# A change to a kernel

A Trainium2 kernel in raw Bass. Each change is traced through the code before it is run; then its result is given, and at the end why.

## The inputs

From the reference program:

~~~python
kernel_name = 'mk_adj_resnorm_d1_adj_r2_b3974e'
_drawn_inputs = setup_inputs
def setup_inputs(seed: int=0):
    np.random.seed(seed)
    _w = jnp.asarray
    def _rec_inputs():
        import jax
        import jax.numpy as jnp
        _gk = jax.random.key(seed)
        x = -0.0002928 + 1 * jax.random.normal(jax.random.fold_in(_gk, 1), (2048, 512), jnp.float32)
        _w = (1.0 + jnp.arange(2048, dtype=jnp.float32)) ** (-0.5)
        _w = _w / _w.mean()
        _pij = jnp.clip(0.00195312 * _w[:, None] * _w[None, :], 0.0, 1.0)
        _a = jax.random.uniform(jax.random.fold_in(_gk, 2), (2048, 2048)) < _pij
        _af = _a.astype(jnp.float32)
        adj = _af
        return (x, adj)
    x, adj = _rec_inputs()
    def _L0_gnn_setup():
        import jax, jax.numpy as jnp
        import numpy as np
        N = 2048
        D_IN = 512
        H = 16
        DH = D_IN // H
        ALPHA = 0.2
        MASK_VAL = -65500.0
        key = jax.random.key(seed)
        ks = jax.random.split(key, 7)
        x = jax.random.normal(ks[0], (N, D_IN), dtype=jnp.float32)
        adj = jax.random.randint(ks[1], (N, N), 0, 2).astype(jnp.float32)
        s = 1.0 / np.sqrt(D_IN)
        W_seq = jax.random.normal(ks[2], (D_IN, D_IN), dtype=jnp.float32) * s
        a1 = jax.random.normal(ks[3], (DH,), dtype=jnp.float32) / np.sqrt(DH)
        a2 = jax.random.normal(ks[4], (DH,), dtype=jnp.float32) / np.sqrt(DH)
        W_out = jax.random.normal(ks[5], (D_IN, D_IN), dtype=jnp.float32) * s
        b_out = jax.random.normal(ks[6], (D_IN,), dtype=jnp.float32) * 0.01
        return {'x': x, 'adj': adj, 'W_seq': W_seq, 'a1': a1, 'a2': a2, 'W_out': W_out, 'b_out': b_out}
    _L0_gnn_all = _L0_gnn_setup()
    _L0_gnn_in = {k: v for k, v in _L0_gnn_all.items() if k in ('W_seq', 'a1', 'a2', 'W_out', 'b_out')}
    del _L0_gnn_all
    return {'x': x, 'adj': adj, 'L0_gnn_W_seq': _L0_gnn_in['W_seq'], 'L0_gnn_a1': _L0_gnn_in['a1'], 'L0_gnn_a2': _L0_gnn_in['a2'], 'L0_gnn_W_out': _L0_gnn_in['W_out'], 'L0_gnn_b_out': _L0_gnn_in['b_out']}
def setup_inputs(seed=0):
    import zlib
    import numpy as np
    out = dict(_drawn_inputs(seed))
    spreads = {}
    factors = {'L0_gnn_b_out': 7.183}
    for name, (base, spread) in spreads.items():
        noise = np.random.default_rng([zlib.crc32(name.encode()), seed]).standard_normal(out[name].shape)
        drawn = base * np.exp(spread * noise) if base else spread * noise
        out[name] = jnp.asarray(drawn.astype(out[name].dtype))
    for name, factor in factors.items():
        out[name] = (out[name] * factor).astype(out[name].dtype)
    return out
~~~

## The kernel

This version passes the check below. Parts that the changes do not touch are left out, as marked.

~~~python
from contextlib import ExitStack
import concourse.bass as bass
from concourse import mybir
F32 = mybir.dt.float32
F16 = mybir.dt.float16
U32 = mybir.dt.uint32
I8 = mybir.dt.int8
F8 = mybir.dt.float8e4
ALU = mybir.AluOpType
ACT = mybir.ActivationFunctionType
AX = mybir.AxisListType
P = 128
N, D, H, DH = 2048, 512, 16, 32
NT = N // P
KT = D // P
SLOPE = 0.2
EPS = 1e-5
HW = DH + 1
VW = 2 * HW
LO = (2.0 ** 11, 1.0)
TOP = 2.0 ** 13
TINY = 2.0 ** -100
EXPONENT = 0x7F800000
EDGE = 56.0
RING = NT
GRP = 4
GROUPS = H // GRP
ITB = 3
BANKS = -(-NT // ITB)
FULL = NT // ITB * ITB
BY_PE, BY_VECTOR = (1, 3), (0, 2)
XS, STAGE, TURNED = 6, 4, 4
FIVE, SIX, SEVEN = (1, 4, 7, 10, 13), (1, 4, 6, 9, 11, 14), (1, 3, 6, 8, 10, 12, 14)
DVE_TILES = ((1, 3, 4, 6, 7, 8, 13), SIX, SEVEN, SEVEN, SIX, SIX, SIX, FIVE, SIX, SIX, SIX, FIVE, SIX, SEVEN, SEVEN, FIVE)
MID, MID_AT = (0,) + (2,) * (H - 1), 7
ROUNDS = (4, 4, 4, 4, 4, 4, 4, 4, 4, 4, 4, 4, 5, 5, 6, 0)
SPLITS = ((1, 2, 3), (4,), (5,), (6,), (7,), (8,), (9,), (10,), (11,), (12,), (13,), (14,), (15,), (), (), ())
PARTS = (slice(0, 4), slice(4, NT))
EARLY = 9
FIRST, SECOND, WHOLE = slice(0, N // 2), slice(N // 2, N), slice(0, N)
DVE_EARLY = {9: (1,), 10: (3, 4), 11: (6,), 12: (7,), 13: (8,)}
ACT_EARLY = {10: 0, 11: 2, 13: 5}
AND_EARLY = {11: (0,), 12: (1,), 13: (2,), 14: (3, 4, 5)}
SUMS_AT = (None, 1) + (4,) * (H - 2)
VALUES_AT = ((2, 7, 10),) + ((1,),) * (H - 1)
HIGH_AT = ((5, 10, 12),) + ((6,),) * (H - 1)
LOW_AT = ((6, 9, 12),) + ((9,),) * (H - 1)
BEHIND_AT = (None, range(2, NT)) + (range(6, NT),) * (H - 3) + ((5, 6, 8, 9),)
FINISH_AT = (11, 12, 13)
THREE_AT = (9, 11, 12)
LAST = 4
def round_range(h):
    first = sum(ROUNDS[:h])
    return range(first, first + ROUNDS[h])
def dve_count(h, jt):
    return sum(len(DVE_TILES[k]) for k in range(h)) + sum(j in DVE_TILES[h] for j in range(jt + 1))
def act_count(h, jt):
    return NT * h + jt + 1 - dve_count(h, jt)
def gat_kernel(nc, x, adj, W_seq, a1, a2, W_out, b_out, out):
    with ExitStack() as ctx:
        def sb(name, shape, dt):
            return ctx.enter_context(nc.sbuf_tensor(name, shape, dt))
        def sem(name):
            return ctx.enter_context(nc.semaphore(name))
        adj8 = sb("adj8", [P, NT, N], I8)
        Vp = sb("Vp", [P, H, NT, 2, VW], F16)
        acc = sb("acc", [P, NT, H * HW], F32)
        abc = sb("abc", [P, 2, N], F32)
        tring = sb("tring", [P, RING, N], I8)
        low = sb("low", [P, NT, VW], F32)
        cab = sb("cab", [P, GRP, NT, VW], F32)
# ... lines 72 to 81 left out
        WC = half + H
        flat = Vp[:].rearrange("p h t s c -> p (h t s c)")
        HV = NT * 2 * VW
        stage = flat[:, 0:2 * STAGE * N].bitcast(F32).rearrange("p (r n) -> p r n", r=STAGE)
        pairs = flat[:, 8 * HV:8 * HV + TURNED * NT // 2 * P].rearrange("p (r q i) -> p r q i", r=TURNED, q=NT // 2)
        Wx = flat[:, 12 * HV:].bitcast(F32)[:, 0:2 * KT * WC].rearrange("p (k s c) -> p k s c", k=KT, s=2)
        early = flat[:, 14 * HV + 256:15 * HV].bitcast(F32)
        nbs = early[:, 0:NT * H].rearrange("p (t h) -> p t h", t=NT)
# ... lines 90 to 100 left out
        E = spare[:, 512:1024].rearrange("p (t s h) -> p t s h", t=NT, s=2)
        row0 = spare[:, 2048:2048 + N]
        WT = spare[:, 1024:1024 + 2 * D].rearrange("p (k n) -> p k n", k=2)
        a12 = adj8[:, 0, 0:8 * DH].bitcast(F32)
        wtmp = [acc[:, (2 + r) * KT:(3 + r) * KT, 0:D].rearrange("p k (h d) -> p k h d", h=H) for r in range(2)]
        Wo_sb = abc[:, 0, :].rearrange("p (k n) -> p k n", k=KT)
        free = flat.bitcast(F32)
        def pair(k):
            return free[:, 2 * k * D:2 * (k + 1) * D].rearrange("p (r n) -> p r n", r=2)
        xr, hT, zt, et, yt, ot = (pair(k) for k in range(6))
        HID = 4
# ... lines 112 to 120 left out
        sums = ctx.enter_context(nc.psum_tensor("sums", [P, BANKS, 512], F32))
        bank = [sums[:, k, :] for k in range(BANKS)]
        bank += [ctx.enter_context(nc.psum_tensor(f"bank{k}", [P, 512], F32))[:] for k in range(BANKS, 8)]
        row0_bank = (bank[6], bank[7], bank[6], bank[7])
        Mps = bank[6][:, 2 * P:2 * P + 2 * H]
        scratch = nc.dram_tensor("a_rows", [H, N], F32, kind="Internal")
# ... lines 127 to 134 left out
        x_turned, x_copied, seq_made, ab_copied, seq_copied = (
            sem(s) for s in ("x_turned", "x_copied", "seq_made", "ab_copied", "seq_copied"))
        adj_cast, noedge_set, adj_fixed = (sem(s) for s in ("adj_cast", "noedge_set", "adj_fixed"))
        adj_turned = [sem(f"adj_turned{r}") for r in range(TURNED)]
        adj_ready, adj_ready_act, nbs_made = sem("adj_ready"), sem("adj_ready_act"), sem("nbs_made")
        u_first, above_first, t_first = sem("u_first"), sem("above_first"), sem("t_first")
        a_turned, a_copied, row0_spread, row0_copied = (sem(s) for s in ("a_turned", "a_copied", "row0_spread", "row0_copied"))
        a_stored, most_ready = [sem(f"a_stored{t}") for t in range(4)], sem("most_ready")
        ones_set, mx_part, mx_ready, mx_turned, mcol_ready, mx_spread, Mb_ready = (
# ... lines 144 to 148 left out
        above, u_ready, t_ready, t_free = sem("above"), sem("u_ready"), sem("t_ready"), sem("t_free")
        bank0_done, low_copied, joined = sem("bank0_done"), sem("low_copied"), sem("joined")
        adj_done, adj_copied, fin_step = sem("adj_done"), sem("adj_copied"), sem("fin_step")
# ... lines 152 to 162 left out
        adj_n = adj.rearrange("(q p s) n -> q s p n", p=P, s=2)
        def x_t(t):
            return x_n[t // 2, t % 2]
        def turned_pairs(it):
            return pairs[:, it % TURNED].bitcast(I8).rearrange("p q (i s) -> p q s i", s=2)
        def wa_bank(n):
            return bank[6 + n][:, 0:2 * H].rearrange("p (r h) -> p r h", r=2)
        def column_parts(i, q):
            if i < NT - 1:
                return ((slice(0, D), bank[q]),)
            return (slice(0, D // 2), bank[q][:, 0:D // 2]), (slice(D // 2, D), bank[2][:, 0:D // 2])
        def slot(jt):
            return tring[:, jt, :]
        def wait_turned(eng, it):
            eng.wait_ge(adj_turned[it % TURNED], 16 * (it // TURNED + 1))
        def mask_columns(h, jt):
            return SECOND if h == 0 and jt < EARLY else WHOLE
        def slot_free(eng, h, jt):
            if h > 0:
                eng.wait_ge(t_free, NT * (h - 1) + jt + 1)
            else:
                wait_turned(eng, jt)
        def projected(t, columns):
            return sums[:, 2 + 2 * (t % 2):4 + 2 * (t % 2), columns]
        def row(h):
            return abc[:, h % 2, :] if h > 0 else row0
        def row_loaded(eng, h):
            if h == 0:
                eng.wait_ge(row0_copied, 4)
            else:
                eng.wait_ge(abc_loaded[h % 2], 16 * ((h + 1) // 2))
        def load_a(eng, r, a):
            eng.dma_start(a_row[:, r, :].rearrange("p (q d) -> p q d", d=DH),
                          a.rearrange("(o q d) -> o q d", o=1, q=1).to_broadcast([1, P // DH, DH])).then_inc(a12_loaded, 16)
        def load_w(eng, k):
            eng.dma_start(Wx[:, k, :, 0:half], W_seq[k * P:(k + 1) * P, :].rearrange("p (s c) -> p s c", s=2)).then_inc(w_loaded[k], 16)
        @block.sync
        def _(sp):
            def load_x(t):
                if t >= XS:
                    sp.wait_ge(x_turned, t - XS + 1)
                sp.dma_start(xs[:, t % XS, :], x_t(t)).then_inc(x_loaded[t % XS], 16)
            def load_adj(t):
                if t >= STAGE:
                    sp.wait_ge(adj_cast, t - STAGE + 1)
                sp.dma_start(stage[:, t % STAGE, :], adj_n[t // 2, t % 2]).then_inc(adj_loaded[t % STAGE], 16)
            load_a(sp, 0, a1)
            load_x(0)
# ... lines 211 to 214 left out
            def turn_adj(it):
                sp.wait_ge(adj_fixed, it + 1)
                if it >= TURNED:
                    sp.wait_ge(adj_ready, it - TURNED + 1)
                sp.dma_start(pairs[:, it % TURNED], tring[:, it, :].bitcast(F16), transpose=True).then_inc(adj_turned[it % TURNED], 16)
            for t in range(NT):
                load_adj(t)
                if t >= STAGE:
# ... lines 223 to 225 left out
            for t in range(NT - STAGE, NT):
                turn_adj(t)
            sp.wait_ge(a_copied, 1)
            for t in range(4):
                sp.dma_start(scratch.rearrange("h (g t n) -> t h g n", g=4, t=4)[t],
                             aT[2 * H * t:2 * H * t + H, :].rearrange("p (g n) -> p g n", g=4)).then_inc(a_stored[t], 16)
            for t in range(4):
                sp.wait_ge(a_stored[t], 16)
            for h in range(1, H):
                if h == 1:
# ... lines 236 to 258 left out
        def _(pe):
            def warm(n, into=bank[2]):
                for _ in range(n):
                    pe.matmul(into[:, 0:2 * P], ones16[:, 0:P], ones16, start=True, stop=True)
            def turn_x(t):
                r = t % 2
                pe.wait_ge(x_loaded[t % XS], 16 * (t // XS + 1))
                if t >= 2:
                    pe.wait_ge(x_copied, t - 1)
                for k in range(KT):
                    mm = pe.transpose(bank[r][:, k * P:(k + 1) * P], xs[:, t % XS, k * P:(k + 1) * P], idf)
                mm.then_inc(x_turned, 1)
# ... lines 271 to 285 left out
            def turn_w(n):
                k = BY_PE[n]
                pe.wait_ge(w_loaded[k], 16)
                for j in range(KT):
                    mm = pe.transpose(bank[6 + n][:, j * P:(j + 1) * P], Wx[:, k, j // 2, j % 2 * P:(j % 2 + 1) * P], idf)
                mm.then_inc(w_turned, 1)
            def w_times_a(n):
                pe.wait_ge(w_copied, n + 1)
                for j in range(KT):
                    mm = pe.matmul(wa_bank(n)[:, :, j * H // KT:(j + 1) * H // KT], WT[:, n, j * P:(j + 1) * P], a_block, start=True, stop=True)
                mm.then_inc(wa_made, 1)
            def spread_row0(c, tiles):
                pe.wait_ge(ab_copied, tiles[-1] + 1)
                if c >= 2:
                    pe.wait_ge(row0_copied, c - 1)
                for t in tiles:
                    mm = pe.transpose(row0_bank[c][:, t % 4 * P:(t % 4 + 1) * P], ab[:, t, 0:1].to_broadcast([P, P]), idf)
                    if t % 4 == 3:
                        mm.then_inc(row0_spread, 1)
# ... lines 305 to 348 left out
            def mask_products(h, jt, tiles):
                for it in tiles:
                    b, c = it // ITB, it % ITB
                    mm = pe.matmul(bank[b][:, c * 2 * VW:(c + 1) * 2 * VW],
                                   slot(jt)[:, it * P:(it + 1) * P].bitcast(F8), Vp[:, h, jt, :, :],
                                   start=(jt == 0 and c == 0), stop=(jt == NT - 1), skip_group_check=True)
                return mm
            def adj_products(s):
                it, g = s % NT, s // NT
                pe.wait_ge(v_ready, GRP * (g + 1) + 1)
                if s == 0:
                    pe.wait_ge(Mb_ready, 1)
# ... lines 361 to 363 left out
                    pe.wait_ge(adj_copied, s - 1)
                for jt in range(NT):
                    for part in range(2):
                        mm = pe.matmul(bank[6 + s % 2][:, 0:GRP * HW], adj8[:, jt, it * P:(it + 1) * P].bitcast(F8),
                                       Vp[:, GRP * g:GRP * (g + 1), jt, part, HW:VW],
                                       start=(jt == 0 and part == 0), stop=(jt == NT - 1 and part == 1))
                mm.then_inc(adj_done, 1)
            for h in range(H):
                pe.wait_ge(v_ready, h + 2 if h > 0 else 1)
                if h > 0:
                    pe.wait_ge(joined, h)
                if h == 0:
                    pe.wait_ge(Mb_ready, 1)
                    for jt in range(EARLY):
                        if jt == PARTS[1].start:
                            pe.wait_ge(v_ready, 2)
                        pe.wait_ge(t_first, jt + 1)
                        mask_products(h, jt, range(NT // 2))
                for jt in range(NT if h < H - 1 else NT - LAST):
                    pe.wait_ge(t_ready, NT * h + jt + 1)
                    mask_products(h, jt, range(NT // 2 if h == 0 and jt < EARLY else 0, NT)).then_inc(t_free, 1)
                    if h == 0 and EARLY // 2 <= jt < NT - 1:
                        warm(3, bank[6])
# ... lines 387 to 389 left out
                if h == H - 1:
                    for b in range(BANKS):
                        for jt in range(NT - LAST, NT):
                            if b == 0:
                                pe.wait_ge(t_ready, NT * h + jt + 1)
                            mm = mask_products(h, jt, range(b * ITB, min((b + 1) * ITB, NT)))
                        if b == 0:
# ... lines 397 to 424 left out
        def _(act):
# ... lines 426 to 428 left out
            def copy_x(t):
                r = t % 2
                act.wait_ge(x_turned, t + 1)
                if t >= 2:
                    act.wait_ge(seq_made, t - 1)
                act.copy(xT[:, r, :], bank[r]).then_inc(x_copied, 1)
            def copy_w(n):
                act.wait_ge(w_turned, n + 1)
                act.copy(WT[:, n, :], bank[6 + n]).then_inc(w_copied, 1)
            def cast_adj(it):
                r = it % 2
                act.wait_ge(adj_loaded[it % STAGE], 16 * (it // STAGE + 1))
                if it >= 2:
                    act.wait_ge(noedge_set, it - 1)
                act.activation(tring[:, it, :], stage[:, it % STAGE, :], ACT.Copy, scale=EDGE,
                               accum_out=deg[:, r:r + 1]).then_inc(adj_cast, 1)
            def copy_adj(it):
                wait_turned(act, it)
                act.copy(adj8[:].rearrange("p (q s) n -> p q s n", s=2)[:, :, :, it * P:(it + 1) * P], turned_pairs(it)).then_inc(adj_ready_act, 1)
            def copy_ab(t):
                act.wait_ge(seq_made, t + 1)
                act.copy(ab[:, t, :].rearrange("p (s h) -> p s h", s=2), projected(t, slice(half, WC))).then_inc(ab_copied, 1)
            def copy_seq(t):
                act.wait_ge(seq_made, t + 1)
                if t == NT - 1:
                    act.wait_ge(nbs_made, NT)
                act.copy(seq[:, t, :, 0:DH].rearrange("p (s h) d -> p s h d", s=2),
                         projected(t, slice(0, half)).rearrange("p s (h d) -> p s h d", d=DH)).then_inc(seq_copied, 1)
            def copy_row0(c):
                act.wait_ge(row0_spread, c + 1)
                act.copy(row(0)[:, c * 512:(c + 1) * 512], row0_bank[c]).then_inc(row0_copied, 1)
            def copy_wa(n):
                act.wait_ge(wa_made, n + 1)
                act.copy(Wx[:, BY_PE[n], :, half:WC], wa_bank(n)).then_inc(wa_copied, 1)
# ... lines 463 to 467 left out
            copy_x(1)
            def sign(h, jt, columns):
                return act.activation(slot(jt)[:, columns], row(h)[:, columns], ACT.Sign, bias=ab[:, jt, H + h:H + h + 1], scale=-1.0)
            for t in range(NT):
# ... lines 472 to 476 left out
                    cast_adj(t - 1)
                if t in (5, 9, 13):
                    copy_row0(t // 4 - 1)
                if t in ACT_EARLY:
                    jt = ACT_EARLY[t]
                    act.wait_ge(ab_copied, jt + 1)
                    act.wait_ge(row0_copied, 2)
                    slot_free(act, 0, jt)
                    sign(0, jt, FIRST).then_inc(u_first, 1)
            cast_adj(NT - 1)
            copy_row0(3)
            copy_seq(NT - 1)
            def mask(h, jt):
                slot_free(act, h, jt)
                sign(h, jt, mask_columns(h, jt)).then_inc(u_ready, 1)
            def factors(n, heads):
                act.wait_ge(e_in, n + 1)
                act.activation(E[:, :, 1, heads], E[:, :, 0, heads], ACT.Exp, scale=-SLOPE).then_inc(e_out, 1)
                act.wait_ge(e_out, 2 * n + 1)
                act.activation(E[:, :, 0, heads], E[:, :, 0, heads], ACT.Exp, scale=-1.0).then_inc(e_out, 1)
            def split_high(k, tiles=slice(0, NT)):
                act.wait_ge(xp_made, k + 2 if k > 0 else 1 + PARTS.index(tiles))
                for s in range(2):
                    high = act.activation(Vp[:, k, tiles, 0, s * HW:(s + 1) * HW], xp[:, tiles, s, :], ACT.Copy, scale=1.0 / LO[s])
                high.then_inc(high_made, 1)
            def copy_adj_sums(s):
                it, g = s % NT, s // NT
                act.wait_ge(adj_done, s + 1)
                act.activation(acc[:, it, GRP * HW * g:GRP * HW * (g + 1)], bank[6 + s % 2][:, 0:GRP * HW],
                               ACT.Copy).then_inc(adj_copied, 1)
            def by_bank(tiles):
                return sums[:, tiles.start // ITB:tiles.stop // ITB, 0:ITB * 2 * VW].rearrange("p b (c w) -> p b c w", c=ITB)
            def copy_low(tiles):
                for s in range(2):
                    if tiles.stop <= FULL:
                        into = low[:, tiles, s * HW:(s + 1) * HW].rearrange("p (b c) w -> p b c w", c=ITB)
                        made = by_bank(tiles)[:, :, :, VW + s * HW:VW + (s + 1) * HW]
                    else:
                        into, made = low[:, FULL, s * HW:(s + 1) * HW], bank[BANKS - 1][:, VW + s * HW:VW + (s + 1) * HW]
                    copied = act.activation(into, made, ACT.Copy, scale=1.0 / LO[s])
                return copied
            factors(0, slice(0, 1))
            split_high(0, PARTS[0])
            copy_adj(NT - 4)
            split_high(0, PARTS[1])
            copy_adj(NT - 3)
            for h in range(H):
                row_loaded(act, h)
                among, behind = ([], []) if h == 0 else (list(round_range(h - 1)[:MID[h - 1]]), list(round_range(h - 1)[MID[h - 1]:]))
                for jt in range(NT):
                    if jt not in DVE_TILES[h]:
                        mask(h, jt)
                    if h == 0 and jt == 2:
                        factors(1, slice(1, H))
                        act.wait_ge(a_turned, 1)
                        act.copy(aT, bank[7]).then_inc(a_copied, 1)
                    if h == 0 and jt == 9:
                        act.wait_ge(r_in, 1)
# ... lines 535 to 553 left out
            def turn_hidden(i):
                act.wait_ge(h_turned, i + 1)
                if i >= 2:
                    act.wait_ge(z_made, i - 1)
                act.copy(hT[:, i % 2, :], bank[6 + i % 2]).then_inc(h_copied, 1)
# ... lines 559 to 578 left out
        def _(dve):
# ... lines 580 to 595 left out
            def fix_adj(it):
                r, rows = it % 2, tring[:, it, :].bitcast(U32)
                dve.wait_ge(adj_cast, it + 1)
                dve.tensor_scalar(noedge[:, 4 * r:4 * r + 4], deg[:, r:r + 1].to_broadcast([P, 4]), 0.0, EDGE,
                                  ALU.is_equal, ALU.mult).then_inc(noedge_set, 1)
                dve.wait_ge(noedge_set, it + 1)
                dve.tensor_tensor(rows, rows, noedge[:, 4 * r:4 * r + 4].bitcast(U32).to_broadcast([P, N // 4]),
                                  ALU.bitwise_or).then_inc(adj_fixed, 1)
            def magnitudes(t, values):
                dve.tensor_reduce(nbs[:, t, :].rearrange("p (s h) -> p s h", s=2), values, AX.X, ALU.max,
                                  apply_absolute_value=True).then_inc(nbs_made, 1)
            def largest(c, tiles):
                dve.wait_ge(ab_copied, tiles.stop)
                dve.wait_ge(nbs_made, tiles.stop)
                dve.tensor_reduce(mxc[:, c, 0:H], ab[:, tiles, H:2 * H].rearrange("p t h -> p h t"), AX.X, ALU.min,
                                  negate=True).then_inc(mx_part, 1)
                dve.tensor_reduce(mxc[:, c, H:2 * H], nbs[:, tiles].rearrange("p t h -> p h t"), AX.X,
                                  ALU.max).then_inc(mx_part, 1)
            def copy_adj(it):
                wait_turned(dve, it)
                dve.tensor_copy(adj8[:].rearrange("p (q s) n -> p q s n", s=2)[:, :, :, it * P:(it + 1) * P], turned_pairs(it)).then_inc(adj_ready, 1)
            def above_row(h, jt, columns):
                return dve.tensor_scalar(slot(jt)[:, columns], row(h)[:, columns], ab[:, jt, H + h:H + h + 1], -1.0, ALU.is_gt, ALU.mult)
            def join_adj(jt, columns):
                words = slot(jt)[:, columns].bitcast(U32)
                return dve.tensor_tensor(words, adj8[:, jt, columns].bitcast(U32), words, ALU.bitwise_and)
            def join_first(jt):
                dve.wait_ge(adj_ready, NT // 2)
                if jt in DVE_TILES[0]:
                    dve.wait_ge(above_first, dve_count(0, jt))
                else:
                    dve.wait_ge(u_first, act_count(0, jt))
                join_adj(jt, FIRST).then_inc(t_first, 1)
            for t in range(NT):
                if t >= 2:
                    fix_adj(t - 2)
                if t >= 4:
                    copy_adj(t - 4)
                for jt in DVE_EARLY.get(t, ()):
                    dve.wait_ge(row0_copied, 2)
                    slot_free(dve, 0, jt)
                    above_row(0, jt, FIRST).then_inc(above_first, 1)
                for jt in AND_EARLY.get(t, ()):
                    join_first(jt)
                if t >= 1:
                    dve.wait_ge(seq_copied, t)
                    magnitudes(t - 1, seq[:, t - 1, :, 0:DH].rearrange("p (s h) d -> p s h d", s=2))
# ... lines 643 to 648 left out
            dve.wait_ge(seq_made, NT)
            dve.tensor_copy(ab[:, NT - 1, :].rearrange("p (s h) -> p s h", s=2), projected(NT - 1, slice(half, WC))).then_inc(ab_copied, 1)
            magnitudes(NT - 1, projected(NT - 1, slice(0, half)).rearrange("p s (h d) -> p s h d", d=DH))
            dve.wait_ge(most_ready, 1)
            dve.wait_ge(ab_copied, NT)
            dve.scalar_tensor_tensor(out=mx[:, 0:H], in0=ab[:, NT - 1, H:2 * H], scalar=-1.0, in1=most[:, 0:H],
                                     op0=ALU.mult, op1=ALU.max)
            dve.wait_ge(nbs_made, NT)
            dve.tensor_tensor(mx[:, H:2 * H], nbs[:, NT - 1, :], most[:, H:2 * H], ALU.max).then_inc(mx_ready, 1)
            join_first(6)
            dve.wait_ge(mx_turned, 1)
            dve.tensor_reduce(mcol[0:2 * H, :], bank[6][0:2 * H, 0:P], AX.X, ALU.max).then_inc(mcol_ready, 1)
            fix_adj(NT - 1)
# ... lines 662 to 664 left out
            dve.wait_ge(vsc_step, 1)
            dve.tensor_scalar(vinv.bitcast(U32), vsc[:].bitcast(U32), EXPONENT, EXPONENT, ALU.bitwise_and, ALU.bitwise_xor).then_inc(vsc_step, 1)
            dve.tensor_scalar(vsc[:].bitcast(U32), vsc[:].bitcast(U32), EXPONENT, None, ALU.bitwise_and).then_inc(vsc_step, 1)
            dve.tensor_copy(Mb, Mps[:, 0:H]).then_inc(Mb_ready, 1)
            Mrow = Mb.unsqueeze(1).to_broadcast([P, NT, H])
            dve.wait_ge(vsc_step, 3)
            def scale_factors(n, heads):
                dve.wait_ge(e_out, 2 * n + 2)
                for s in range(2):
                    dve.scalar_tensor_tensor(out=Es[:, :, s, heads], in0=E[:, :, s, heads], scalar=LO[s] * TOP / 2,
                                             in1=vinv[:, heads].unsqueeze(1).to_broadcast([P, NT, heads.stop - heads.start]),
                                             op0=ALU.mult, op1=ALU.mult).then_inc(e_scaled, 1)
# ... lines 677 to 680 left out
            def values(k, tiles=slice(0, NT)):
                n = tiles.stop - tiles.start
                dve.tensor_tensor(xp[:, tiles], seq[:, tiles, k, :].unsqueeze(2).to_broadcast([P, n, 2, HW]),
                                  Es[:, tiles, :, k:k + 1].to_broadcast([P, n, 2, HW]), ALU.mult).then_inc(xp_made, 1)
            def split_low(k, tiles=slice(0, NT)):
                dve.wait_ge(high_made, k + 2 if k > 0 else 1 + PARTS.index(tiles))
                for s in range(2):
                    low = dve.scalar_tensor_tensor(out=Vp[:, k, tiles, 1, s * HW:(s + 1) * HW],
                                                   in0=Vp[:, k, tiles, 0, s * HW:(s + 1) * HW], scalar=-LO[s],
                                                   in1=xp[:, tiles, s, :], op0=ALU.mult, op1=ALU.add)
                low.then_inc(v_ready, 1)
            def join(h, tiles):
                into, lo = cab[:, h % GRP, tiles, :], low[:, tiles, :]
                if tiles.stop <= FULL:
                    high = sums[:, tiles.start // ITB:tiles.stop // ITB, 0:ITB * 2 * VW].rearrange("p b (c w) -> p b c w", c=ITB)[:, :, :, 0:VW]
                    into, lo = (t.rearrange("p (b c) w -> p b c w", c=ITB) for t in (into, lo))
                else:
                    high, into, lo = bank[BANKS - 1][:, 0:VW], cab[:, h % GRP, FULL, :], low[:, FULL, :]
                return dve.tensor_tensor(into, lo, high, ALU.add)
            def finish(step, first, n, done, tiles=slice(0, NT)):
                nt, k = tiles.stop - tiles.start, first % GRP
                part = [cab[:, k:k + n, tiles, s * HW:(s + 1) * HW].rearrange("p h t c -> p t h c") for s in range(2)]
                acc_h, R = seq[:, tiles, first:first + n, :], ab[:, tiles, first:first + n]
                if step == 0:
                    dve.wait_ge(adj_copied, NT * (first // GRP + 1))
                    dve.tensor_tensor(acc_h, acc_h, part[1], ALU.subtract).then_inc(fin_step, 1)
                if step == 1:
                    dve.wait_ge(r_out, 1)
                    dve.wait_ge(fin_step, 3 * done + 1)
                    dve.tensor_tensor(acc_h, acc_h, R.unsqueeze(3).to_broadcast([P, nt, n, HW]), ALU.mult).then_inc(fin_step, 1)
                if step == 2:
                    dve.wait_ge(fin_step, 3 * done + 2)
                    dve.tensor_tensor(acc_h, acc_h, part[0], ALU.add).then_inc(fin_step, 1)
            def inverse(n, tiles, heads):
                dve.reciprocal(rden[:, tiles, heads], seq[:, tiles, heads, DH]).then_inc(den_inv, 1)
                dve.wait_ge(den_inv, n + 1)
                dve.tensor_tensor(rden[:, tiles, heads], rden[:, tiles, heads],
                                  vsc[:, heads].unsqueeze(1).to_broadcast([P, tiles.stop - tiles.start, heads.stop - heads.start]),
                                  ALU.mult).then_inc(rden_ready, 1)
            def compare(h, jt):
                slot_free(dve, h, jt)
                above_row(h, jt, mask_columns(h, jt)).then_inc(above, 1)
            values(0, PARTS[0])
            join_first(7)
            split_low(0, PARTS[0])
            values(0, PARTS[1])
            join_first(8)
            copy_adj(NT - 2)
            split_low(0, PARTS[1])
            copy_adj(NT - 1)
            for h in range(H):
                row_loaded(dve, h)
                for jt in range(NT):
                    if jt + 1 in DVE_TILES[h]:
                        compare(h, jt + 1)
                    if h == 0 and jt == 0:
                        dve.wait_ge(adj_ready, NT - 2)
                        dve.wait_ge(adj_ready_act, 2)
                    if jt in DVE_TILES[h]:
                        dve.wait_ge(above, dve_count(h, jt))
                    else:
                        dve.wait_ge(u_ready, act_count(h, jt))
                    join_adj(jt, mask_columns(h, jt)).then_inc(t_ready, 1)
                    if h == 0 and jt == 0:
                        dve.wait_ge(Mb_ready, 1)
                        dve.tensor_tensor(E[:, :, 0, 1:H], ab[:, :, H + 1:2 * H], Mrow[:, :, 1:H], ALU.add).then_inc(e_in, 1)
# ... lines 747 to 760 left out
                    if h > 0 and jt == SUMS_AT[h]:
                        dve.wait_ge(low_copied, h)
                        if h > GRP:
                            dve.wait_ge(fin_step, 3 * (h - GRP))
                        join(h - 1, slice(0, FULL))
                        join(h - 1, slice(FULL, NT)).then_inc(joined, 1)
                    for k, at in zip(SPLITS[h], LOW_AT[h]):
                        if jt == at:
# ... lines 769 to 773 left out
                    if GRP <= h < H - 1 and jt in FINISH_AT:
                        finish(FINISH_AT.index(jt), h - GRP, 1, h - GRP)
                    if h == H - 1 and jt in THREE_AT:
                        finish(THREE_AT.index(jt), H - GRP, GRP - 1, H - GRP)
            def hidden(i):
                if i >= HID:
                    dve.wait_ge(h_turned, i - HID + 1)
                dve.tensor_tensor(hid[:, i % HID, :].rearrange("p (h d) -> p h d", h=H), seq[:, i, :, 0:DH],
                                  rden[:, i, :].unsqueeze(2).to_broadcast([P, H, DH]), ALU.mult).then_inc(hid_ready, 1)
            for part, tiles in enumerate((slice(0, ITB), slice(ITB, NT))):
                done = H - GRP + 1 + part
                dve.wait_ge(low_copied, H + part)
                if part == 0:
                    join(H - 1, tiles).then_inc(joined, 1)
                else:
                    join(H - 1, slice(ITB, FULL))
                    join(H - 1, slice(FULL, NT)).then_inc(joined, 1)
                dve.wait_ge(joined, H + part)
                for step in range(3):
# ... lines 793 to 800 left out
            def bias(i, c, made, n):
                dve.wait_ge(z_made, n)
                dve.tensor_tensor(zt[:, i % 2, c], made, bout[:, c], ALU.add).then_inc(z_ready, 1)
            def elu(i, c, n):
                r = i % 2
                dve.wait_ge(e_ready, n)
                if i >= 2:
                    dve.wait_ge(out_ready, i - 1)
                dve.scalar_tensor_tensor(out=yt[:, r, c], in0=zt[:, r, c], scalar=0.0, in1=et[:, r, c],
                                         op0=ALU.max, op1=ALU.add).then_inc(elu_ready, 1)
                dve.wait_ge(elu_ready, n)
                dve.wait_ge(xr_loaded[r], 16 * (i // 2 + 1))
                dve.scalar_tensor_tensor(out=yt[:, r, c], in0=yt[:, r, c], scalar=-1.0, in1=xr[:, r, c],
                                         op0=ALU.add, op1=ALU.add).then_inc(y_ready, 1)
            def statistics(i):
                r = i % 2
                dve.wait_ge(y_ready, i + 1)
                dve.bn_stats(stats[:, r, 0:6], yt[:, r, :]).then_inc(stats_ready, 1)
                dve.wait_ge(stats_ready, i + 1)
                if i >= 2:
                    dve.wait_ge(shift_ready, i - 1)
                dve.bn_aggr(mv[:, r, :], stats[:, r, 0:6]).then_inc(mv_ready, 1)
# ... lines 823 to 874 left out
            def inverse_deviation(i):
                r = i % 2
                pool.wait_ge(mv_ready, i + 1)
                if i >= 2:
                    pool.wait_ge(out_ready, i - 1)
                pool.tensor_scalar(rstd[:, r:r + 1], mv[:, r, 1:2], EPS, None, ALU.add).then_inc(v_eps, 1)
                pool.wait_ge(v_eps, i + 1)
                pool.tensor_tensor(rstd[:, r:r + 1], rstd[:, r:r + 1], mhalf, ALU.pow).then_inc(rstd_ready, 1)
                if i < NT - 1:
                    pool.wait_ge(rstd_ready, i + 1)
                    pool.tensor_scalar(shift[:, r:r + 1], mv[:, r, 0:1], rstd[:, r:r + 1], -1.0, ALU.mult, ALU.mult).then_inc(shift_ready, 1)
# ... lines 886 to 888 left out
_INS = ["x", "adj", "L0_gnn_W_seq", "L0_gnn_a1", "L0_gnn_a2", "L0_gnn_W_out", "L0_gnn_b_out"]
def kernel(**inputs):
# ... lines 891 to 896 left out
    for name in _INS:
        a = _np.ascontiguousarray(inputs[name])
        arrays[f"in_{name}_dram"] = a
        args.append(nc.dram_tensor(f"in_{name}_dram", a.shape, _mybir.dt.from_np(a.dtype), kind="ExternalInput").ap())
    args.append(nc.dram_tensor("out_0_dram", (N, D), F32, kind="ExternalOutput").ap())
# ... lines 902 to 905 left out
~~~

## The check

Each version is built for the chip and then run in the instruction-level simulator with its race detector on. The run must end, and the outputs must be finite and agree with the reference within bounds. A version can fail by a data race, a semaphore race, a deadlock, NaN or inf, wrong values, a read of memory that it has not written, or a refusal by the build. The simulator fills memory that was never written with NaN and refuses most reads of bytes that still belong to an earlier tile. The race detector takes semaphore waits and drains, with what follows from them, as order. Queue order serves between TensorE's matmuls and transposes, except in the row-tile case below; on another engine it does not order a compute instruction's write after an earlier compute instruction's read, whatever the distance. It also counts as data races, when nothing orders them, two engines on one PSUM bank and 32-partition quadrant, reads included; two matmuls from different row tiles of one tiling mode into one bank and quadrant; and two Pool instructions in which different Q7 cores both read or both write the same 16 partitions, the cores being counted from each operand's start partition. A wait on an engine's compute instruction covers its earlier compute instructions. Most reads of SBUF or PSUM bytes last written under another tensor's name are refused, padding included.

## Change 1, to the kernel above

~~~diff
--- before.py
+++ after.py
@@ -29,18 +29,18 @@
 BANKS = -(-NT // ITB)
 FULL = NT // ITB * ITB
 BY_PE, BY_VECTOR = (1, 3), (0, 2)
-XS, STAGE, TURNED = 6, 4, 4
-FIVE, SIX, SEVEN = (1, 4, 7, 10, 13), (1, 4, 6, 9, 11, 14), (1, 3, 6, 8, 10, 12, 14)
-DVE_TILES = ((1, 3, 4, 6, 7, 8, 13), SIX, SEVEN, SEVEN, SIX, SIX, SIX, FIVE, SIX, SIX, SIX, FIVE, SIX, SEVEN, SEVEN, FIVE)
+XS, STAGE, TURNED = 6, 4, 8
+FOUR, SIX, EIGHT = (4, 5, 10, 11), (2, 3, 6, 7, 12, 13), (2, 3, 6, 7, 10, 11, 14, 15)
+DVE_TILES = ((2, 3, 6, 7),) + (SIX,) * (H - 4) + (EIGHT, SIX, FOUR)
 MID, MID_AT = (0,) + (2,) * (H - 1), 7
 ROUNDS = (4, 4, 4, 4, 4, 4, 4, 4, 4, 4, 4, 4, 5, 5, 6, 0)
 SPLITS = ((1, 2, 3), (4,), (5,), (6,), (7,), (8,), (9,), (10,), (11,), (12,), (13,), (14,), (15,), (), (), ())
 PARTS = (slice(0, 4), slice(4, NT))
-EARLY = 9
-FIRST, SECOND, WHOLE = slice(0, N // 2), slice(N // 2, N), slice(0, N)
-DVE_EARLY = {9: (1,), 10: (3, 4), 11: (6,), 12: (7,), 13: (8,)}
-ACT_EARLY = {10: 0, 11: 2, 13: 5}
-AND_EARLY = {11: (0,), 12: (1,), 13: (2,), 14: (3, 4, 5)}
+EARLY, MORE = 12, 6
+FIRST, THIRD, SECOND, LATE, WHOLE = (slice(a * N // 4, b * N // 4) for a, b in ((0, 2), (2, 3), (2, 4), (3, 4), (0, 4)))
+COMPARE_EARLY = {9: range(0, 2), 10: range(2, 6), 11: range(6, 8), 13: range(8, 10), 15: range(10, EARLY)}
+COMPARE_MORE = {14: range(MORE)}
+AND_EARLY = {11: (0, 1), 12: (2, 3), 13: (4,)}
 SUMS_AT = (None, 1) + (4,) * (H - 2)
 VALUES_AT = ((2, 7, 10),) + ((1,),) * (H - 1)
 HIGH_AT = ((5, 10, 12),) + ((6,),) * (H - 1)
@@ -62,7 +62,7 @@
             return ctx.enter_context(nc.sbuf_tensor(name, shape, dt))
         def sem(name):
             return ctx.enter_context(nc.semaphore(name))
-        adj8 = sb("adj8", [P, NT, N], I8)
+        adj8 = sb("adj8", [P, NT // 2, 2 * N], I8)
         Vp = sb("Vp", [P, H, NT, 2, VW], F16)
         acc = sb("acc", [P, NT, H * HW], F32)
         abc = sb("abc", [P, 2, N], F32)
@@ -83,7 +83,6 @@
         flat = Vp[:].rearrange("p h t s c -> p (h t s c)")
         HV = NT * 2 * VW
         stage = flat[:, 0:2 * STAGE * N].bitcast(F32).rearrange("p (r n) -> p r n", r=STAGE)
-        pairs = flat[:, 8 * HV:8 * HV + TURNED * NT // 2 * P].rearrange("p (r q i) -> p r q i", r=TURNED, q=NT // 2)
         Wx = flat[:, 12 * HV:].bitcast(F32)[:, 0:2 * KT * WC].rearrange("p (k s c) -> p k s c", k=KT, s=2)
         early = flat[:, 14 * HV + 256:15 * HV].bitcast(F32)
         nbs = early[:, 0:NT * H].rearrange("p (t h) -> p t h", t=NT)
@@ -102,6 +101,8 @@
         row0 = spare[:, 2048:2048 + N]
         WT = spare[:, 1024:1024 + 2 * D].rearrange("p (k n) -> p k n", k=2)
         a12 = adj8[:, 0, 0:8 * DH].bitcast(F32)
+        masks = tring[:].rearrange("p (q r) n -> p q (r n)", r=2)
+        edge_bytes, mask_bytes = (t.rearrange("p q (n s) -> p q n s", s=2) for t in (adj8[:], masks))
         wtmp = [acc[:, (2 + r) * KT:(3 + r) * KT, 0:D].rearrange("p k (h d) -> p k h d", h=H) for r in range(2)]
         Wo_sb = abc[:, 0, :].rearrange("p (k n) -> p k n", k=KT)
         free = flat.bitcast(F32)
@@ -136,8 +137,7 @@
             sem(s) for s in ("x_turned", "x_copied", "seq_made", "ab_copied", "seq_copied"))
         adj_cast, noedge_set, adj_fixed = (sem(s) for s in ("adj_cast", "noedge_set", "adj_fixed"))
         adj_turned = [sem(f"adj_turned{r}") for r in range(TURNED)]
-        adj_ready, adj_ready_act, nbs_made = sem("adj_ready"), sem("adj_ready_act"), sem("nbs_made")
-        u_first, above_first, t_first = sem("u_first"), sem("above_first"), sem("t_first")
+        nbs_made, above_first, t_first = sem("nbs_made"), sem("above_first"), sem("t_first")
         a_turned, a_copied, row0_spread, row0_copied = (sem(s) for s in ("a_turned", "a_copied", "row0_spread", "row0_copied"))
         a_stored, most_ready = [sem(f"a_stored{t}") for t in range(4)], sem("most_ready")
         ones_set, mx_part, mx_ready, mx_turned, mcol_ready, mx_spread, Mb_ready = (
@@ -163,8 +163,6 @@
         adj_n = adj.rearrange("(q p s) n -> q s p n", p=P, s=2)
         def x_t(t):
             return x_n[t // 2, t % 2]
-        def turned_pairs(it):
-            return pairs[:, it % TURNED].bitcast(I8).rearrange("p q (i s) -> p q s i", s=2)
         def wa_bank(n):
             return bank[6 + n][:, 0:2 * H].rearrange("p (r h) -> p r h", r=2)
         def column_parts(i, q):
@@ -172,16 +170,17 @@
                 return ((slice(0, D), bank[q]),)
             return (slice(0, D // 2), bank[q][:, 0:D // 2]), (slice(D // 2, D), bank[2][:, 0:D // 2])
         def slot(jt):
-            return tring[:, jt, :]
+            return mask_bytes[:, jt // 2, :, jt % 2]
         def wait_turned(eng, it):
             eng.wait_ge(adj_turned[it % TURNED], 16 * (it // TURNED + 1))
         def mask_columns(h, jt):
-            return SECOND if h == 0 and jt < EARLY else WHOLE
+            return WHOLE if h > 0 or jt >= EARLY else SECOND if jt >= MORE else LATE
         def slot_free(eng, h, jt):
             if h > 0:
-                eng.wait_ge(t_free, NT * (h - 1) + jt + 1)
+                eng.wait_ge(t_free, NT * (h - 1) + jt // 2 * 2 + 2)
             else:
-                wait_turned(eng, jt)
+                for it in range(jt // 2 * 2, jt // 2 * 2 + 2):
+                    wait_turned(eng, it)
         def projected(t, columns):
             return sums[:, 2 + 2 * (t % 2):4 + 2 * (t % 2), columns]
         def row(h):
@@ -215,8 +214,9 @@
             def turn_adj(it):
                 sp.wait_ge(adj_fixed, it + 1)
                 if it >= TURNED:
-                    sp.wait_ge(adj_ready, it - TURNED + 1)
-                sp.dma_start(pairs[:, it % TURNED], tring[:, it, :].bitcast(F16), transpose=True).then_inc(adj_turned[it % TURNED], 16)
+                    wait_turned(sp, it - TURNED)
+                sp.dma_start(adj8[:].bitcast(F16)[:, :, it * P:(it + 1) * P],
+                             tring[:, it, :].bitcast(F16), transpose=True).then_inc(adj_turned[it % TURNED], 16)
             for t in range(NT):
                 load_adj(t)
                 if t >= STAGE:
@@ -364,7 +364,7 @@
                     pe.wait_ge(adj_copied, s - 1)
                 for jt in range(NT):
                     for part in range(2):
-                        mm = pe.matmul(bank[6 + s % 2][:, 0:GRP * HW], adj8[:, jt, it * P:(it + 1) * P].bitcast(F8),
+                        mm = pe.matmul(bank[6 + s % 2][:, 0:GRP * HW], edge_bytes[:, jt // 2, it * P:(it + 1) * P, jt % 2].bitcast(F8),
                                        Vp[:, GRP * g:GRP * (g + 1), jt, part, HW:VW],
                                        start=(jt == 0 and part == 0), stop=(jt == NT - 1 and part == 1))
                 mm.then_inc(adj_done, 1)
@@ -377,7 +377,7 @@
                     for jt in range(EARLY):
                         if jt == PARTS[1].start:
                             pe.wait_ge(v_ready, 2)
-                        pe.wait_ge(t_first, jt + 1)
+                        pe.wait_ge(t_first, jt // 2 + 1)
                         mask_products(h, jt, range(NT // 2))
                 for jt in range(NT if h < H - 1 else NT - LAST):
                     pe.wait_ge(t_ready, NT * h + jt + 1)
@@ -442,9 +442,6 @@
                     act.wait_ge(noedge_set, it - 1)
                 act.activation(tring[:, it, :], stage[:, it % STAGE, :], ACT.Copy, scale=EDGE,
                                accum_out=deg[:, r:r + 1]).then_inc(adj_cast, 1)
-            def copy_adj(it):
-                wait_turned(act, it)
-                act.copy(adj8[:].rearrange("p (q s) n -> p q s n", s=2)[:, :, :, it * P:(it + 1) * P], turned_pairs(it)).then_inc(adj_ready_act, 1)
             def copy_ab(t):
                 act.wait_ge(seq_made, t + 1)
                 act.copy(ab[:, t, :].rearrange("p (s h) -> p s h", s=2), projected(t, slice(half, WC))).then_inc(ab_copied, 1)
@@ -477,12 +474,6 @@
                     cast_adj(t - 1)
                 if t in (5, 9, 13):
                     copy_row0(t // 4 - 1)
-                if t in ACT_EARLY:
-                    jt = ACT_EARLY[t]
-                    act.wait_ge(ab_copied, jt + 1)
-                    act.wait_ge(row0_copied, 2)
-                    slot_free(act, 0, jt)
-                    sign(0, jt, FIRST).then_inc(u_first, 1)
             cast_adj(NT - 1)
             copy_row0(3)
             copy_seq(NT - 1)
@@ -517,9 +508,7 @@
                 return copied
             factors(0, slice(0, 1))
             split_high(0, PARTS[0])
-            copy_adj(NT - 4)
             split_high(0, PARTS[1])
-            copy_adj(NT - 3)
             for h in range(H):
                 row_loaded(act, h)
                 among, behind = ([], []) if h == 0 else (list(round_range(h - 1)[:MID[h - 1]]), list(round_range(h - 1)[MID[h - 1]:]))
@@ -611,32 +600,29 @@
                                   negate=True).then_inc(mx_part, 1)
                 dve.tensor_reduce(mxc[:, c, H:2 * H], nbs[:, tiles].rearrange("p t h -> p h t"), AX.X,
                                   ALU.max).then_inc(mx_part, 1)
-            def copy_adj(it):
-                wait_turned(dve, it)
-                dve.tensor_copy(adj8[:].rearrange("p (q s) n -> p q s n", s=2)[:, :, :, it * P:(it + 1) * P], turned_pairs(it)).then_inc(adj_ready, 1)
             def above_row(h, jt, columns):
                 return dve.tensor_scalar(slot(jt)[:, columns], row(h)[:, columns], ab[:, jt, H + h:H + h + 1], -1.0, ALU.is_gt, ALU.mult)
-            def join_adj(jt, columns):
-                words = slot(jt)[:, columns].bitcast(U32)
-                return dve.tensor_tensor(words, adj8[:, jt, columns].bitcast(U32), words, ALU.bitwise_and)
-            def join_first(jt):
-                dve.wait_ge(adj_ready, NT // 2)
-                if jt in DVE_TILES[0]:
-                    dve.wait_ge(above_first, dve_count(0, jt))
-                else:
-                    dve.wait_ge(u_first, act_count(0, jt))
-                join_adj(jt, FIRST).then_inc(t_first, 1)
+            def join_adj(q, columns):
+                words, edges = (t[:, q, 2 * columns.start:2 * columns.stop].bitcast(U32) for t in (masks, adj8))
+                return dve.tensor_tensor(words, edges, words, ALU.bitwise_and)
+            def join_first(q, compared):
+                dve.wait_ge(above_first, compared)
+                join_adj(q, FIRST).then_inc(t_first, 1)
             for t in range(NT):
                 if t >= 2:
                     fix_adj(t - 2)
-                if t >= 4:
-                    copy_adj(t - 4)
-                for jt in DVE_EARLY.get(t, ()):
+                for jt in COMPARE_EARLY.get(t, ()):
                     dve.wait_ge(row0_copied, 2)
                     slot_free(dve, 0, jt)
                     above_row(0, jt, FIRST).then_inc(above_first, 1)
-                for jt in AND_EARLY.get(t, ()):
-                    join_first(jt)
+                for jt in COMPARE_MORE.get(t, ()):
+                    dve.wait_ge(row0_copied, 3)
+                    above_row(0, jt, THIRD).then_inc(above_first, 1)
+                if t == 11:
+                    for it in range(NT // 2):
+                        wait_turned(dve, it)
+                for q in AND_EARLY.get(t, ()):
+                    join_first(q, 2 * q + 2)
                 if t >= 1:
                     dve.wait_ge(seq_copied, t)
                     magnitudes(t - 1, seq[:, t - 1, :, 0:DH].rearrange("p (s h) d -> p s h d", s=2))
@@ -655,7 +641,7 @@
                                      op0=ALU.mult, op1=ALU.max)
             dve.wait_ge(nbs_made, NT)
             dve.tensor_tensor(mx[:, H:2 * H], nbs[:, NT - 1, :], most[:, H:2 * H], ALU.max).then_inc(mx_ready, 1)
-            join_first(6)
+            join_first(EARLY // 2 - 1, EARLY + MORE)
             dve.wait_ge(mx_turned, 1)
             dve.tensor_reduce(mcol[0:2 * H, :], bank[6][0:2 * H, 0:P], AX.X, ALU.max).then_inc(mcol_ready, 1)
             fix_adj(NT - 1)
@@ -721,26 +707,23 @@
                 slot_free(dve, h, jt)
                 above_row(h, jt, mask_columns(h, jt)).then_inc(above, 1)
             values(0, PARTS[0])
-            join_first(7)
             split_low(0, PARTS[0])
             values(0, PARTS[1])
-            join_first(8)
-            copy_adj(NT - 2)
             split_low(0, PARTS[1])
-            copy_adj(NT - 1)
             for h in range(H):
                 row_loaded(dve, h)
                 for jt in range(NT):
                     if jt + 1 in DVE_TILES[h]:
                         compare(h, jt + 1)
                     if h == 0 and jt == 0:
-                        dve.wait_ge(adj_ready, NT - 2)
-                        dve.wait_ge(adj_ready_act, 2)
-                    if jt in DVE_TILES[h]:
-                        dve.wait_ge(above, dve_count(h, jt))
-                    else:
-                        dve.wait_ge(u_ready, act_count(h, jt))
-                    join_adj(jt, mask_columns(h, jt)).then_inc(t_ready, 1)
+                        for it in range(NT // 2, NT):
+                            wait_turned(dve, it)
+                    if jt % 2 == 1:
+                        if jt in DVE_TILES[h]:
+                            dve.wait_ge(above, dve_count(h, jt))
+                        else:
+                            dve.wait_ge(u_ready, act_count(h, jt))
+                        join_adj(jt // 2, SECOND if h == 0 and jt < EARLY else WHOLE).then_inc(t_ready, 2)
                     if h == 0 and jt == 0:
                         dve.wait_ge(Mb_ready, 1)
                         dve.tensor_tensor(E[:, :, 0, 1:H], ab[:, :, H + 1:2 * H], Mrow[:, :, 1:H], ALU.add).then_inc(e_in, 1)
~~~

### Trace

**Step 1. The hunks in order.**
- Constants: `TURNED` 4 to 8; `DVE_TILES` now in pairs; `EARLY, MORE = 12, 6`; new column ranges `THIRD`, `LATE`; new early schedules.
- `adj8` becomes `[P, 8, 4096]`, same bytes; `pairs` goes; new views `masks`, `edge_bytes`, `mask_bytes`.
- Semaphores `adj_ready`, `adj_ready_act`, `u_first` go; four more `adj_turned`.
- `slot(jt)` is a step-2 byte view of `tring` rows 2q, 2q+1; `slot_free` waits per pair.
- `turn_adj` transposes straight into `adj8`.
- PE: `adj_products` reads `edge_bytes`; the `t_first` wait is `jt // 2 + 1`.
- ACT: `copy_adj` and the early `sign` go.
- DVE: `copy_adj` goes; `join_adj` works per pair; `t_ready` rises by 2.

**Step 2. Layout.** The destination `adj8.bitcast(F16)[:, :, it*128:(it+1)*128]` is `[P, 8, 128]`, the shape of the old `pairs[:, r]`. Byte `2*(it*128+i)+s` of row q holds tile jt = 2q+s, node it*128+i, which is `edge_bytes[:, q, n, s]`. `mask_bytes` is laid out the same, so the word-wise AND over bytes `2*start:2*stop` matches. Offsets are multiples of 256 bytes, so the 32-byte alignment of a DMA transpose holds, and all transposes stay on SP. The stationary operand has column step 2, inside the range the Trainium skill, "TensorE: Matmul & The Clock Gate", gives for fast weight load. Whether `.bitcast(F8)` accepts a step-2 view, the Trainium skill does not say; the element size is unchanged.

**Step 3. `adj_turned` ring.** Semaphore r reaches 16 for it = r and 32 for it = r+8. `wait_turned(sp, it - TURNED)` holds it = 8 until it = 0 has landed, so each semaphore carries one DMA at a time. Waiters for 16: does the second increment race them? SP's own wait orders the two DMAs, and `>= 16` is met by the first. Closed.

**Step 4. `a12` in `adj8[:, 0, 0:256]`.** `turn_adj(0)` overwrites these bytes, after `adj_fixed >= 1` from `fix_adj(0)` at DVE t = 2. Before, `copy_adj(0)` and `copy_adj(1)` at t = 4 and t = 5 did so. The readers of `a12` lie in left-out lines, so this stays open.

**Step 5. Early compares against the transposes' reads of `tring`.** Columns FIRST of pair q are bytes 0..2047, all of row 2q; SECOND is row 2q+1. `slot_free(dve, 0, jt)` waits for both rows.
- t = 9: jt 0, 1 wait turned 0, 1; `fix_adj` has reached 7.
- t = 10: jt 2..5 wait turned 2..5.
- t = 11: jt 6, 7, then turned 0..7; fix at 9.
- t = 13: jt 8, 9 need value 32 on semaphores 0, 1; fix at 11.
- t = 15: jt 10, 11; fix at 13.

Can this deadlock? SP issues `turn_adj` behind `load_adj`, in partly left-out lines, with the last four after the loop. `load_adj(13)` needs `adj_cast >= 10`, which ACT gives at t = 10 after `noedge_set >= 8`. No cycle appears in the printed lines. THIRD at t = 14 writes rows 1, 3, 5, already waited for at t = 9, 10, and `row0_copied >= 3` comes from ACT t = 13.

**Step 6. The `ab` reads of `above_row`.** The printed loop has no `ab_copied` wait. The old loop read `ab[:, jt]` at t ≥ jt+5 at the nearest. The new nearest reads are jt = 7 at t = 11, jt = 9 at t = 13 and jt = 11 at t = 15. By t = 15 DVE has waited `seq_copied >= 14`, and `row0_copied >= 3` at t = 14. That copy follows `spread_row0(2)`, which waited `ab_copied >= tiles[-1] + 1`, 12 if chunk 2 ends at tile 11. For jt ≤ 7, `row0_copied >= 2` covers it the same way. For jt = 8, 9 at t = 13 the cover is `seq_copied >= 12`, which depends on the left-out ACT order. Open, with a margin of four trips.

**Step 7. `join_first`.** `above_first` counts: 2 at t = 9, 6, 8, 10 at t = 13, 16 at t = 14, 18 at t = 15. Waits: q = 0, 1 need 2, 4; q = 2, 3 need 6, 8; q = 4 needs 10; q = 5 needs 18 = `EARLY + MORE`. Each equals the count after compare 2q+1. FIRST edges come from it = 0..7, waited for at t = 11. PE waits `t_first >= jt//2 + 1`, up to 6; six increments exist.

**Step 8. Head 0, main loop.** `DVE_TILES[0] = (2, 3, 6, 7)`. jt 0..5 take LATE, with THIRD already written; jt 6..11 take SECOND; jt 12..15 WHOLE. Every column is written once. THIRD and LATE are disjoint bytes, and the wait for 18 covers the THIRD writes before the join reads them. `join_adj(q, SECOND)` needs it = 8..15, waited for at jt = 0. With the wait `above >= dve_count(0, 3) = 2`, both compares of pair 1 are covered. For jt = 1, `u_ready >= act_count(0, 1) = 2` covers both signs. All tuples hold whole pairs, so one engine writes both tiles and the later count covers the earlier. ACT's `mask(0, jt)` lost the explicit `ab_copied` wait only for the early `sign`; `factors` waits on `e_in`, which follows DVE's `ab_copied >= NT`.

**Step 9. `t_ready` by 2 and `t_free`.** Values run 2, 4, … 16 per head. PE waits `NT*h + jt + 1`: jt = 0 waits for 1, met at 2; jt = 1 waits for 2. One incrementer in DVE order, so one increment meets each wait. The tuple has 1 + 12 + 3 = 16 entries. At h = 1, jt = 2 or 3: `t_free >= 4`, PE's products of jt = 3 in head 0, which follow its reads of both tiles and the join through `t_ready`. Is there a cycle? `compare(h, jt+1)` at DVE step jt = 1 comes before `join_adj(0)`, but waits only on head h−1's PE work, which needs head h−1 joins. For h = 15 the largest wait is 16·14 + 16 = 240, given within head 14. Closed.

**Step 10. Interleaved writes and removed waits.** Two compares, or two signs, of a pair write disjoint bytes of the same words with no wait between them. At byte level no access overlaps; a coarser footprint would see two writes on one engine. PE reads of FIRST in head 0 overlap in time only with writes to row 2q+1, which are disjoint. `adj_products` reads `adj8` after PE has met a `t_ready` that follows all sixteen `wait_turned`, if its call lies after the jt loop's first wait (left-out lines). `Vp` loses the `pairs` tenant; `stage` covers heads 0..7 and is released by `adj_cast`. `split_high(0)` on ACT follows `cast_adj(NT - 1)`; `fix_adj(15)` waits `adj_cast >= 16` on DVE before `values`, and `xp_made` carries that order to ACT.

**Step 11. Weighing.** No printed line shows a fault: counts agree, coverage of columns is complete, and each read follows a wait. The remaining risks are a refusal of the step-2 fp8 view or the strided transpose destination, and the `a12` overwrite now two trips earlier. The riskiest new access is a mask write over a `tring` row that a transpose still reads, closed by `for it in range(jt // 2 * 2, jt // 2 * 2 + 2): wait_turned(eng, it)`. The forecast is a pass.

Verdict before the run: it passes the check (chance of passing: 66 in 100).

### Result

The version failed with a data race.

~~~text
RaceCondition: Single-core race (core 0)
READ(cab) without proper synchronization with prior op WRITE(cab) which is DVE instruction #439, but this READ is only synchronized with DVE instructions through #437.
Prior Instruction I-9371 : DVE TensorTensor wait:S[fin_step]>=33 out=[dt.float32@cab_set+2112:[[4224, 128], [1, 990]]] in=[dt.float32@low_set:[[1056, 128], [1, 990]], dt.float32@sums_set:[[3072, 128], [512, 5], [132, 3], [1, 66]]] op=AluOpType.add 
Current Instruction I-9382 : DVE TensorTensor wait:S[adj_copied]>=64 out=[dt.float32@acc_set+396:[[8448, 128], [528, 16], [1, 99]]] in=[dt.float32@acc_set+396:[[8448, 128], [528, 16], [1, 99]], dt.float32@cab_set+33:[[4224, 128], [66, 16], [1056, 3], [1, 33]]] op=AluOpType.subtract  update:S[fin_step]++1
~~~

## Trying a fix

The prior write, DVE #439 (`fin_step` >= 33 = 3 * (15 - `GRP`), `cab` offset 2112 = slot 2), is `join(14, slice(0, FULL))` at `h` = 15, `jt` = 4. The read (`adj_copied` >= 64, offset 396 = 12 * 33) is step 0 of `finish` at `jt` = 9, over heads 12 to 14. With `FIVE`, compare 7 followed the join, and the `above` wait at `jt` = 7 covered it. `FOUR` puts compares 4 and 5 before the join and compare 10 still unwaited at the read. Thus `above` at `jt` = 5 stops short of #439. The new last tuple is the trigger. The repair can be a wait on the join itself: `joined` reaches 15 with it. The single-head finishes read joins from three heads back, covered by later `above` waits.

~~~diff
--- before.py
+++ after.py
@@ -758,4 +758,5 @@
                         finish(FINISH_AT.index(jt), h - GRP, 1, h - GRP)
                     if h == H - 1 and jt in THREE_AT:
+                        dve.wait_ge(joined, H - 1)
                         finish(THREE_AT.index(jt), H - GRP, GRP - 1, H - GRP)
             def hidden(i):
~~~

Head 14's second join raises `joined` to 15 and follows #439 on the same engine, so waiting for `H - 1` covers both writes before any of the three steps reads `cab`. That increment is issued at `jt` = 4, so the wait cannot deadlock; the increment to 16 comes after the loop, behind the wait. The paired schedule may still have removed incidental cover in the left-out output stage, which the run had not fully reached. A pass is likelier than not. Chance of passing: 77 in 100.

The patched version passed the check.

The run confirms that the wait removes the race and that nothing behind it fails; the patched version was not run on a chip. The change is kept whole. "The single-head finishes" holds for the printed calls, heads 0 to 10; head 11's call is not printed. Waiting for `joined >= first + n` in step 0 would likely serve every printed call in the head loop (not run); the last head, joined in two parts, keeps its own wait for `H + part`.

## Why change 1 failed

The rule comes from the check: on DVE only waits and drains, with what follows from them, order a read after an earlier write, and a wait on a compute instruction covers its engine's earlier compute instructions. Before the change, the `above` wait for `compare(15, 7)` gave that cover by accident of the schedule. After it, the next `above` wait that covers the join comes at jt = 11, past the first reading trip.

The checker asks for more than the skill page's measurements do. The Trainium skill, "VectorE: DVE Perf Modes", reports that in the cases measured one intervening DVE op removes the stale read. At least four lie between here, so likely only the checker objects (not run on a chip).

The trace in hindsight. No step visited `join` or `finish`, which the diff leaves unchanged. Step 1 noted "`DVE_TILES` now in pairs", and step 8 closed it with "All tuples hold whole pairs, so one engine writes both tiles and the later count covers the earlier". That treats `dve.wait_ge(above, ...)` as guarding only the masks. It assumed, unchecked, that moving those waits cost no other ordering.

The printed code showed the gap. Step 0 of `finish` waits only on `adj_copied`, and `THREE_AT` starts at 9, five trips after the join that writes a slot it reads. Listing DVE's waits on its own instructions for h = 15, jt = 4..9, under `FIVE` and under `FOUR` shows the lost cover. Some lines of that loop are left out and could hold further waits; the message shows that none of them covered the join.

Step 11's "No printed line shows a fault" and "each read follows a wait" are therefore false. The `a12` overwrite and the step-2 fp8 view remain in the patched version and raised nothing in the simulator.

To carry over. When a schedule constant moves the points at which an engine other than TensorE waits on its own semaphore, list that engine's unchanged pairs of accesses to the same bytes, at least one of them a write, that have no wait of their own. For each affected trip, the last head included, check that a drain, or a wait that covers the earlier access, still falls between them.
